# A change to a kernel

A Trainium2 kernel in Tile for eight cores. Each change is traced through the code before it is run; then its result is given, and at the end why.

## The inputs

From the reference program:

~~~python
kernel_name = 'mk_recurrent_d1_jaxref_r8_5aaa19'
_drawn_inputs = setup_float32
def setup_float32(seed: int=0):
    np.random.seed(seed)
    _w = jnp.asarray
    def _L0_attn_setup():
        import jax, jax.numpy as jnp
        import numpy as np
        KEY_DIM = 128
        SCALE = KEY_DIM ** (-0.5)
        key = jax.random.key(0)
        k1, k2, k3, k4 = jax.random.split(key, 4)
        B, S, E = (4, 256, 128)
        x = jax.random.normal(k1, (B, S, E), dtype=jnp.float32)
        WQ = jax.random.normal(k2, (KEY_DIM, E), dtype=jnp.float32) * E ** (-0.5)
        WK = jax.random.normal(k3, (KEY_DIM, E), dtype=jnp.float32) * E ** (-0.5)
        WV = jax.random.normal(k4, (KEY_DIM, E), dtype=jnp.float32) * E ** (-0.5)
        return {'x': x, 'WQ': WQ, 'WK': WK, 'WV': WV}
    _L0_attn_in = _L0_attn_setup()
    def _L0_ffn_setup():
        import jax, jax.numpy as jnp
        import numpy as np
        EPS = 1e-06
        N_EXPERTS = 8
        def _rms_norm(x, scale, eps=EPS):
            mean_sq = jnp.mean(x.astype(jnp.float32) ** 2, axis=-1, keepdims=True)
            s = scale.astype(jnp.float32) * jax.lax.rsqrt(mean_sq + eps)
            return x * s.astype(x.dtype)
        def _dist2(x, y):
            nx = jnp.sum(x ** 2, axis=-1)[..., :, None]
            ny = jnp.sum(y ** 2, axis=-1)[..., None, :]
            return nx + ny - 2.0 * (x @ y.T)
        key = jax.random.key(0)
        ks = jax.random.split(key, 5)
        dim, hidden, E = (128, 256, N_EXPERTS)
        x = jax.random.normal(ks[0], (4, 256, dim), dtype=jnp.float32)
        scale = jnp.ones((dim,), dtype=jnp.float32)
        centroids = jax.random.normal(ks[1], (E, dim), dtype=jnp.float32)
        up_w = jax.random.normal(ks[2], (E, dim, hidden * 2), dtype=jnp.float32) * dim ** (-0.5)
        down_w = jax.random.normal(ks[3], (E, hidden, dim), dtype=jnp.float32) * hidden ** (-0.5)
        return {'x': x, 'scale': scale, 'centroids': centroids, 'up_w': up_w, 'down_w': down_w}
    _L0_ffn_in = _L0_ffn_setup()
    _d = {'L0_attn_x': _L0_attn_in['x'], 'L0_attn_WQ': _L0_attn_in['WQ'], 'L0_attn_WK': _L0_attn_in['WK'], 'L0_attn_WV': _L0_attn_in['WV'], 'L0_ffn_scale': _L0_ffn_in['scale'], 'L0_ffn_centroids': _L0_ffn_in['centroids'], 'L0_ffn_up_w': _L0_ffn_in['up_w'], 'L0_ffn_down_w': _L0_ffn_in['down_w']}
    _x0 = _d['L0_attn_x']
    _d['L0_attn_x'] = jax.random.normal(jax.random.fold_in(jax.random.key(0), 1), (4, 512, 128), dtype=_x0.dtype)
    del _x0
    return _d
def setup_float32(seed=0):
    import zlib
    import numpy as np
    out = dict(_drawn_inputs(seed))
    spreads = {'L0_ffn_scale': (1.0, 0.2)}
    factors = {}
    for name, (base, spread) in spreads.items():
        noise = np.random.default_rng([zlib.crc32(name.encode()), seed]).standard_normal(out[name].shape)
        drawn = base * np.exp(spread * noise) if base else spread * noise
        out[name] = jnp.asarray(drawn.astype(out[name].dtype))
    for name, factor in factors.items():
        out[name] = (out[name] * factor).astype(out[name].dtype)
    return out
def setup_inputs():
    return {k: jnp.asarray(v).astype(jnp.bfloat16) for k, v in setup_float32(0).items()}
~~~

## The kernel

This version passes the check below.

~~~python
from contextlib import ExitStack
import concourse.bass as bass
import concourse.tile as tile
from concourse import mybir
from concourse.libnrt import PhysicalAddress
from concourse.replica_groups import get_dma_mask_from_physical
BF = mybir.dt.bfloat16
F32 = mybir.dt.float32
ALU = mybir.AluOpType
ACT = mybir.ActivationFunctionType
AX = mybir.AxisListType
NEG = -1.0e30
SCALE = 128.0 ** -0.5
def input_shard_spec():
    return {"L0_attn_x": (("core_a", "core_b"), None, None)}
def kernel(tc, ins, outs):
    nc = tc.nc
    x, out = ins["L0_attn_x"], outs[0]
    wq, wk, wv = ins["L0_attn_WQ"], ins["L0_attn_WK"], ins["L0_attn_WV"]
    scale, cent = ins["L0_ffn_scale"], ins["L0_ffn_centroids"]
    up, down = ins["L0_ffn_up_w"], ins["L0_ffn_down_w"]
    mm = nc.tensor.matmul
    dve, act, gp, pe = nc.vector, nc.scalar, nc.gpsimd, nc.tensor
    with ExitStack() as es:
        pool = es.enter_context(tc.sbuf_pool(name="sb", bufs=1))
        ps = es.enter_context(tc.psum_pool(name="ps", bufs=1))
        def sb(shape, dt, name):
            return pool.tile(shape, dt, name=name)
        def bank(tag, name, dt=F32):
            return ps.tile([128, 512 if dt == F32 else 1024], dt, name=name, tag=tag)
        def fl(ap):
            return ap.rearrange("p a b -> p (a b)")
        every = [sb([128, 8, 128], BF, f"every{i}") for i in range(2)]
        res = [sb([128, 128], BF, f"res{i}") for i in range(2)]
        with tc.manual_schedule():
            x_sb = sb([128, 4, 128], BF, "x_sb")
            cent_sb = sb([128, 128], BF, "cent_sb")
            sc_d = sb([128, 1], BF, "sc_d")
            wqk = sb([128, 2, 128], BF, "wqk")
            wv_sb = sb([128, 128], BF, "wv_sb")
            up_sb = sb([128, 8, 512], BF, "up_sb")
            dn_sb = sb([128, 8, 2, 128], BF, "dn_sb")
            one = sb([128, 128], BF, "one")
            dve.memset(one[:], 1.0)
            dve.memset(cent_sb[:], 0.0)
            nc.sync.dma_start(out=x_sb[:].rearrange("p (h q) e -> p h (q e)", q=2), in_=x.rearrange("b (h p q) e -> p (b h) (q e)", p=128, q=2))
            act.preload_act_table_set("natural_log_exp_and_others")
            act.dma_start(out=sc_d[:], in_=scale.rearrange("(d o) -> d o", o=1))
            nc.sync.dma_start(out=cent_sb[0:8, :], in_=cent[:, :])
            act.dma_start(out=wqk[:, 0, :], in_=wq[:, :])
            nc.sync.dma_start(out=wqk[:, 1, :], in_=wk[:, :])
            nc.sync.dma_start(out=up_sb[:, 0:4], in_=up[0:4].rearrange("e d h -> d e h"))
            nc.sync.dma_start(out=wv_sb[:], in_=wv[:, :])
            nc.sync.dma_start(out=up_sb[:, 4:8], in_=up[4:8].rearrange("e d h -> d e h"))
            nc.sync.dma_start(out=dn_sb[:], in_=down.rearrange("e (p k) d -> p e k d", k=2))
            zero = sb([128, 128], BF, "zero")
            dve.memset(zero[:], 0.0)
            cneg = sb([128, 128], BF, "cneg")
            dve.memset(cneg[:], -1.0 / 128)
            hneg = sb([128, 128], BF, "hneg")
            dve.memset(hneg[:], -0.5)
            eps = sb([128, 1], F32, "eps")
            dve.memset(eps[:], 1e-11)
            mhalf = sb([128, 2], F32, "mhalf")
            dve.memset(mhalf[:], -0.5)
            vpar = dve.partition_id() % 2
            ident = sb([128, 128], BF, "ident")
            gp.affine_select(out=ident[:], in_=one[:], pattern=[[1, 128]], compare_op=ALU.is_equal, fill=0.0, base=0, channel_multiplier=-1)
            mS = sb([128, 3, 128], BF, "mS")
            for k, op in ((0, ALU.is_gt), (1, ALU.is_ge)):
                gp.affine_select(out=mS[:, k], in_=zero[:], pattern=[[-1, 128]], compare_op=op, fill=NEG, base=0, channel_multiplier=1)
            cmat = sb([128, 128], BF, "cmat")
            gp.affine_select(out=cmat[:], in_=cneg[:], pattern=[[1, 128]], compare_op=ALU.not_equal, fill=1.0 - 1.0 / 128, base=0, channel_multiplier=-1)
            ident2 = sb([128, 128], BF, "ident2")
            gp.tensor_scalar(ident2[:], ident[:], 2.0, None, ALU.mult)
            scf = sb([128, 1], F32, "scf")
            gp.tensor_copy(scf[:], sc_d[:])
            own = lambda i: bass.ds(vpar + 2 * i, 1)
            xv = x_sb[:].rearrange("p (i q) d -> p i q d", q=2)
            warm_t = bank("P2", "warm")
            def warm(n, w=512, wt=None):
                for _ in range(n):
                    mm((wt or warm_t)[:, 0:w].rearrange("p (a b) -> p a b", b=128), lhsT=one[:], rhs=one[:].rearrange("p (a b) -> p a b", a=1).broadcast_to([128, w // 128, 128]), start=True, stop=True)
            warm(4)
            S = [bank(f"S{i}", f"S{i}") for i in range(2)]
            def prefill(i, q):
                c = 256 * i + 128 * q
                mm(S[i][:, c:c + 128], lhsT=ident[:], rhs=mS[:, 1 + q, :], start=(q == 0), stop=False, skip_group_check=True)
            xl = sb([128, 4, 128], BF, "xl")
            st = sb([128, 4, 6], F32, "st")
            mv = sb([128, 4, 2], F32, "mv")
            chl = sb([128, 2, 8], BF, "chl")
            ct = sb([128, 8], BF, "ct")
            sq = sb([128, 8], F32, "sq")
            shl = sb([128, 2, 8], BF, "shl")
            xoT = sb([128, 2, 128], BF, "xoT")
            cT = sb([128, 2, 8], BF, "cT")
            lnv = sb([128, 2], F32, "lnv")
            rr = sb([128, 2], F32, "rr")
            rp = sb([128, 2], F32, "rp")
            ve = sb([128, 4], F32, "ve")
            rs = sb([128, 4], F32, "rs")
            w2 = sb([128, 2, 8], F32, "w2")
            lg = sb([128, 2, 8], F32, "lg")
            lmax = sb([128, 2, 1], F32, "lmax")
            oh = sb([128, 2, 8], BF, "oh")
            xr = sb([128, 2, 128], BF, "xr")
            xn = sb([128, 4, 128], BF, "xn")
            xrT = sb([128, 2, 128], BF, "xrT")
            xnT = sb([128, 4, 128], BF, "xnT")
            wvT = sb([128, 128], BF, "wvT")
            A = sb([128, 128], BF, "A")
            M = sb([128, 2, 8, 128], BF, "M")
            xre = sb([128, 2, 8, 128], BF, "xre")
            zT = sb([128, 256], BF, "zT")
            nm = sb([128, 2], F32, "nm")
            def rstd(e, j0):
                gp.tensor_scalar(ve[:, j0:j0 + 2], mv[:, j0:j0 + 2, 1], 1e-5, None, ALU.add)
                gp.tensor_tensor(rs[:, j0:j0 + 2], ve[:, j0:j0 + 2], mhalf[:], ALU.pow)
            def rms(eng, i):
                eng.tensor_scalar(xr[:, i], xl[:, i], mv[:, i, 0:1], rr[:, i:i + 1], ALU.subtract, ALU.mult)
            dve.tensor_copy(mS[:, 2], mS[:, bass.ds(vpar, 1), :])
            dve.bn_stats(out=st[:, 0], in_=x_sb[:, own(0), :])
            dve.bn_stats(out=st[:, 1], in_=x_sb[:, own(1), :])
            dve.bn_aggr(out=mv[:, 0], in_=st[:, 0])
            dve.tensor_copy(xl[:, 0:2].rearrange("p i (q d) -> p i q d", q=1), xv[:, :, bass.ds(vpar, 1), :])
            prefill(0, 0)
            prefill(0, 1)
            warm(1, 512)
            p_c = bank("P0", "p_c", BF)
            pe.transpose(p_c[:, 0:8], cent_sb[:], ident[:, 0:8])
            p_c2 = bank("P4", "p_c2", BF)
            pe.transpose(p_c2[:, 0:8], cent_sb[:], ident[:, 0:8])
            act.activation(shl[:, 0], p_c2[:, 0:8], ACT.Square)
            act.copy(ct[:], p_c2[:, 0:8])
            dve.tensor_tensor(chl[:, 0], p_c[:, 0:8], sc_d[:].broadcast_to([128, 8]), ALU.mult)
            dve.bn_aggr(out=mv[:, 1], in_=st[:, 1])
            dve.scalar_tensor_tensor(chl[:, 1], p_c[:, 0:8], scf[:], chl[:, 0], ALU.mult, ALU.subtract)
            dve.tensor_tensor(sq[:], ct[:], ct[:], ALU.mult)
            dve.tensor_copy(xl[:, 2:4].rearrange("p i (q d) -> p i q d", q=1), xv[:, :, bass.ds(vpar * -1 + 1, 1), :])
            dve.tensor_tensor(shl[:, 1], sq[:], shl[:, 0], ALU.subtract)
            rstd(gp, 0)
            act.activation(lnv[:], mv[:, 0:2, 1], ACT.Ln, bias=eps[:], scale=1.0 + 1e-6)
            act.activation(rp[:], lnv[:], ACT.Exp, scale=0.5)
            warm(1, 384)
            p_x = bank("P1", "p_x", BF)
            for i in range(2):
                pe.transpose(p_x[:, 128 * i:128 * i + 128], xl[:, i], ident[:])
            p_m = bank("P5", "p_m")
            p_n = bank("P3", "p_n")
            for k in range(2):
                mm(p_m[:, 0:8], lhsT=cmat[:], rhs=chl[:, k], start=(k == 0), stop=(k == 1))
            prefill(1, 0)
            for k in range(2):
                mm(p_n[:, 0:8], lhsT=hneg[:], rhs=shl[:, k], start=(k == 0), stop=(k == 1))
            prefill(1, 1)
            warm(1, 128)
            p_a = bank("P4", "p_a")
            mm(p_a[:, 0:128], lhsT=wqk[:, 0], rhs=wqk[:, 1], start=True, stop=True)
            act.copy(fl(xoT[:]), p_x[:, 0:256])
            dve.tensor_copy(cT[:, 0], p_m[:, 0:8])
            dve.reciprocal(rr[:], rp[:])
            dve.tensor_tensor(cT[:, 1], p_m[:, 0:8], cT[:, 0], ALU.subtract)
            rms(dve, 0)
            dve.bn_stats(out=st[:, 2], in_=xl[:, 2])
            rms(gp, 1)
            p_l = bank("P5", "p_l")
            for i in range(2):
                for k in range(2):
                    mm(p_l[:, 8 * i:8 * i + 8], lhsT=xoT[:, i], rhs=cT[:, k], start=(k == 0), stop=(k == 1))
            warm(1, 128)
            for i in range(2):
                act.activation(w2[:, i], p_n[:, 0:8], ACT.Copy, scale=rp[:, i:i + 1])
            act.copy(A[:], p_a[:, 0:128])
            act.preload_act_table_set("exp_and_others")
            dve.tensor_tensor(lg[:], p_l[:, 0:16].rearrange("p (i e) -> p i e", i=2), w2[:], ALU.add)
            warm2 = bank("P0", "warm2")
            tiles = {"p_r": bank("P1", "p_r", BF), "S0": S[0], "S1": S[1]}
            warm(1, 128, warm2)
            pe.transpose(tiles["p_r"][:, 0:128], xr[:, 0], ident[:])
            warm(4, 128, warm2)
            def pt(name, dt=F32):
                if name not in tiles:
                    tiles[name] = bank(tags[name], name, dt)
                return tiles[name]
            tg = sb([128, 2, 2, 128], F32, "tg")
            ug = sb([128, 2, 2, 128], F32, "ug")
            ac = sb([128, 2, 2, 128], BF, "ac")
            ae = sb([128, 2, 2, 8, 128], BF, "ae")
            gf = sb([128, 2, 128], BF, "gf")
            o_sb = sb([128, 2, 128], BF, "o_sb")
            rsum = sb([128, 2], F32, "rsum")
            rinv = sb([128, 2], F32, "rinv")
            pr = sb([128, 2, 4, 128], BF, "pr")
            pT = sb([128, 2, 4, 128], BF, "pT")
            uT = sb([128, 2, 128], BF, "uT")
            engines = {"A": act, "D": dve, "G": gp, "P": pe}
            def copy(eng, dst, src, scale=None):
                if eng is act:
                    act.activation(dst, src, ACT.Copy, scale=1.0 if scale is None else scale)
                elif scale is None:
                    eng.tensor_copy(dst, src)
                else:
                    eng.tensor_scalar(dst, src, scale, None, ALU.mult)
            def bn(e, j):
                dve.bn_stats(out=st[:, j], in_=xl[:, j])
            def agg(e, j):
                dve.bn_aggr(out=mv[:, j], in_=st[:, j])
            def gate_max(e):
                dve.tensor_reduce(lmax[:, :, 0], lg[:], AX.X, ALU.max)
            def one_hot(e):
                dve.tensor_tensor(oh[:], lg[:], lmax[:].broadcast_to([128, 2, 8]), ALU.is_ge)
            def norm(e, j):
                e.tensor_scalar(xn[:, j], xl[:, j], mv[:, j, 0:1], rs[:, j:j + 1], ALU.subtract, ALU.mult)
            def norm_t(e, j):
                pe.transpose(pt("p_xo" if j < 2 else "p_xt", BF)[:, 128 * (j % 2):128 * (j % 2) + 128], xn[:, j], ident[:])
            def norm_tc(e, h):
                copy(e, xnT[:, h:4:2], pt("p_xt" if h else "p_xo")[:, 0:256].rearrange("p (j t) -> p j t", j=2))
            def rms_t(e, i):
                pe.transpose(pt("p_r")[:, 128 * i:128 * i + 128], xr[:, i], ident[:])
            def rms_tc(e, i):
                copy(e, xrT[:, i], pt("p_r")[:, 128 * i:128 * i + 128], scf[:])
            def mask(e, i, e0):
                for k in range(4):
                    pe.transpose(pt(f"pm{i}{e0}", BF)[:, 128 * k:128 * k + 128], oh[:, i, e0 + k:e0 + k + 1].broadcast_to([128, 128]), ident[:])
            def mask_c(e, i, e0):
                copy(e, fl(M[:, i, e0:e0 + 4]), pt(f"pm{i}{e0}")[:, 0:512])
            def masked_in(e, i, e0, n, psum=False):
                s_ = slice(e0, e0 + n)
                m = pt(f"pm{i}0")[:, 128 * e0:128 * (e0 + n)].rearrange("p (e t) -> p e t", e=n) if psum else M[:, i, s_]
                dve.tensor_tensor(xre[:, i, s_], xrT[:, i:i + 1].broadcast_to([128, n, 128]), m, ALU.mult)
            def up_proj(e, i, k, e0, n):
                h = pt(f"h{i}{k}")
                for x_ in range(e0, e0 + n):
                    for v in (1, 0):
                        mm(h[:, 128 * v:128 * v + 128], lhsT=up_sb[:, x_, 256 * v + k:256 * v + 256:2], rhs=xre[:, i, x_], start=(x_ == 0 and v == 1), stop=(x_ == 7), skip_group_check=True)
            def tanh_g(e, i, k):
                act.activation(tg[:, i, k], pt(f"h{i}{k}")[:, 128:256], ACT.Tanh, scale=0.5)
            def gate(e, i, k):
                dve.scalar_tensor_tensor(ug[:, i, k], tg[:, i, k], 1.0, pt(f"h{i}{k}")[:, 128:256], ALU.add, ALU.mult)
            def gated(e, i, k):
                dve.tensor_tensor(ac[:, i, k], ug[:, i, k], pt(f"h{i}{k}")[:, 0:128], ALU.mult)
            def masked_act(e, i, k, e0, n):
                e.tensor_tensor(ae[:, i, k, e0:e0 + n], ac[:, i, k:k + 1].broadcast_to([128, n, 128]), M[:, i, e0:e0 + n], ALU.mult)
            def skip_add(e, i):
                mm(pt(f"py{i}")[:, 0:128], lhsT=ident2[:], rhs=xn[:, i], start=True, stop=False, skip_group_check=True)
            left = [16, 16]
            def down_proj(e, i, k, e0, n):
                for x_ in range(e0, e0 + n):
                    left[i] -= 1
                    mm(pt(f"py{i}")[:, 0:128], lhsT=ae[:, i, k, x_], rhs=dn_sb[:, x_, k], start=False, stop=(left[i] == 0), skip_group_check=True)
            nk = (256, 512)
            def query(e):
                mm(pt("p_z")[:, 0:256].rearrange("p (i t) -> p i t", i=2), lhsT=A[:], rhs=xnT[:, 0:4:2], start=True, stop=True)
            def query_c(e):
                copy(e, zT[:], pt("p_z")[:, 0:256], SCALE)
            def scores(e, i):
                mm(S[i][:, 0:nk[i]], lhsT=zT[:, 128 * i:128 * i + 128], rhs=fl(xnT[:])[:, 0:nk[i]], start=False, stop=True, skip_group_check=True)
            def row_max(e, i):
                dve.tensor_reduce(nm[:, i:i + 1], S[i][:, 0:nk[i]], AX.X, ALU.max, negate=True)
            def softmax_exp(e, i):
                act.activation(fl(pr[:, i])[:, 0:nk[i]], S[i][:, 0:nk[i]], ACT.Exp, bias=nm[:, i:i + 1], accum_out=rsum[:, i:i + 1])
            def recip(e, i):
                dve.reciprocal(rinv[:, i:i + 1], rsum[:, i:i + 1])
            def prob_t(e, i):
                for j in range(2 * i + 2):
                    pe.transpose(pt(f"pp{i}", BF)[:, 128 * j:128 * j + 128], pr[:, i, j], ident[:])
            def prob_tc(e, i):
                copy(e, fl(pT[:, i])[:, 0:nk[i]], pt(f"pp{i}")[:, 0:nk[i]])
            def mix(e, i):
                for j in range(2 * i + 2):
                    mm(pt(f"pu{i}")[:, 0:128], lhsT=xn[:, (0, 2, 1, 3)[j]], rhs=pT[:, i, j], start=(j == 0), stop=(j == 2 * i + 1))
            def mix_c(e, i):
                copy(e, uT[:, i], pt(f"pu{i}")[:, 0:128])
            def value_t(e):
                pe.transpose(pt("p_wv", BF)[:, 0:128], wv_sb[:], ident[:])
            def value_tc(e):
                copy(e, wvT[:], pt("p_wv")[:, 0:128])
            def attend(e, i):
                mm(pt(f"po{i}")[:, 0:128], lhsT=uT[:, i], rhs=wvT[:], start=True, stop=True)
            def attend_c(e, i):
                copy(e, o_sb[:, i], pt(f"po{i}")[:, 0:128], rinv[:, i:i + 1])
            def silu(e, i):
                act.activation(gf[:, i], pt(f"py{i}")[:, 0:128], ACT.Silu, scale=0.5)
            def gate_out(e, i):
                dve.tensor_tensor(gf[:, i], gf[:, i], o_sb[:, i], ALU.mult)
            def add_x(e, i):
                dve.tensor_tensor(res[i][:], gf[:, i], xl[:, i], ALU.add)
            tags = dict(item.split(":") for item in """
                pm00:P0 pm04:P5 pm10:P4 pm14:P3 h01:P2 h00:P1 p_xo:P5 p_wv:P4 p_xt:P3 p_z:P5 h11:P4 py0:P3 py1:P2 h10:P5
                pp0:S0 pp1:S1 pu0:S0 po0:P4 pu1:S1 po1:S1
            """.split())
            order = """
                gate_max()D one_hot()D mask(0,0)P bn(3)D rms_tc(0)D mask(0,4)P agg(2)D rms_t(1)P agg(3)D mask(1,0)P mask(1,4)P
                mask_c(0,4)A masked_in(0,0,2,1)D up_proj(0,1,0,2)P norm(1)G mask_c(1,0)A rstd(2)G rms_tc(1)D mask_c(1,4)A
                norm(2)G masked_in(0,2,2,1)D up_proj(0,0,0,2)P norm(0)D masked_in(0,4,4)D norm_t(1)P up_proj(0,1,2,2)P
                norm(3)D norm_t(0)P up_proj(0,0,2,2)P mask_c(0,0)D value_t()P norm_tc(0)A up_proj(0,1,4,4)P masked_in(1,0,4)D
                value_tc()D norm_t(2)P tanh_g(0,1)A gate(0,1)D masked_in(1,4,4)D norm_t(3)P query()P up_proj(0,0,4,4)P
                query_c()A up_proj(1,1,0,4)P norm_tc(1)A gated(0,1)D scores(0)P skip_add(0)P scores(1)P masked_act(0,1,4,2)G
                tanh_g(0,0)A up_proj(1,1,4,4)P gate(0,0)D row_max(0)D softmax_exp(0)A row_max(1)D tanh_g(1,1)A softmax_exp(1)A
                gated(0,0)D skip_add(1)P up_proj(1,0,0,4)P prob_t(0)P up_proj(1,0,4,4)P gate(1,1)D recip(0)D
                masked_act(0,1,6,2)G prob_t(1)P prob_tc(0)A masked_act(0,1,0,4)D mix(0)P gated(1,1)D tanh_g(1,0)A
                masked_act(0,0,4,2)G masked_act(0,0,6,2)G masked_act(0,0,0,4)D mix_c(0)A down_proj(0,1,4,2)P
                down_proj(0,0,4,2)P down_proj(0,1,6,2)P recip(1)D down_proj(0,0,6,2)P silu_table()A attend(0)P
                masked_act(1,1,6,2)G gate(1,0)D down_proj(0,1,0,4)P prob_tc(1)D masked_act(1,1,4,2)G gated(1,0)D mix(1)P
                masked_act(1,1,0,4)D masked_act(1,0,0,4)D down_proj(0,0,0,4)P down_proj(1,1,0,4)P attend_c(0)D
                down_proj(1,1,6,2)P down_proj(1,0,0,4)P down_proj(1,1,4,2)P mix_c(1)A attend(1)P masked_act(1,0,6,2)D
                masked_act(1,0,4,2)G down_proj(1,0,6,2)P down_proj(1,0,4,2)P silu(0)A attend_c(1)A silu(1)A gate_out(0)D
                add_x(0)D gate_out(1)D add_x(1)D
            """
            def silu_table(e):
                act.preload_act_table(ACT.Silu)
            steps = {f.__name__: f for f in (rstd, silu_table, bn, agg, gate_max, one_hot, norm, norm_t, norm_tc, rms_t, rms_tc, mask, mask_c, masked_in, up_proj, tanh_g, gate, gated, masked_act, skip_add, down_proj, query, query_c, scores, row_max, softmax_exp, recip, prob_t, prob_tc, mix, mix_c, value_t, value_tc, attend, attend_c, silu, gate_out, add_x)}
            for item in order.split():
                name, rest = item.split("(")
                args, eng = rest.split(")")
                steps[name](engines[eng], *[int(a) for a in args.split(",") if a])
        ov = out.rearrange("b (i p q) e -> i p b (q e)", p=128, i=2)
        with tc.collective(replica_groups=[list(range(8))], shared_outs=[t[:] for t in every], sems=2) as cc:
            for arm in tc.SwitchCoreId([mybir.EngineType.Pool, mybir.EngineType.SP], n=128):
                lgc = arm.logical
                base = lgc - lgc % 8
                r = lgc % 8
                k = int(arm)
                chip = range(k - k % 8, k - k % 8 + 8)
                dst = [q for q in chip if PhysicalAddress.from_phys(q).to_logical() == base][0]
                pa = PhysicalAddress.from_phys(dst)
                mask = get_dma_mask_from_physical(k, dst)
                n = sum(bin(get_dma_mask_from_physical(q, dst)).count("1") for q in chip)
                for i in range(2):
                    cc.remote_dma(every[i][:, r, :], res[i][:], remote_sem=cc.sems[i], pid=pa.pnc, routing_id=pa.rid, dma_engine_mask=mask)
                if r == 0:
                    for i in range(2):
                        cc.wait_inc(cc.sems[i], n, acquire=[every[i][:]])
                        nc.sync.dma_start(out=ov[i], in_=every[i][:].rearrange("p (b q) e -> p b (q e)", b=4))
~~~

## The check

Each version is built for the chip and then run in the instruction-level simulator with its race detector on. The run must end, and the outputs must be finite and agree with the reference within bounds. A version can fail by a data race, a semaphore race, a deadlock, NaN or inf, wrong values, a read of memory that it has not written, or a refusal by the build. The simulator fills memory that was never written with NaN and refuses most reads of bytes that still belong to an earlier tile. Tile gives a tile its slot at its first write; tiles of one tag take their slots in the order in which the code first writes them, while other ready work may be reordered; a deadlock over slots is found when the kernel is built.

## Change 1, to the kernel above

~~~diff
--- before.py
+++ after.py
@@ -40,8 +40,10 @@
             wv_sb = sb([128, 128], BF, "wv_sb")
             up_sb = sb([128, 8, 512], BF, "up_sb")
             dn_sb = sb([128, 8, 2, 128], BF, "dn_sb")
-            one = sb([128, 128], BF, "one")
-            dve.memset(one[:], 1.0)
+            ones = sb([128, 512], BF, "ones")
+            dve.memset(ones[:, 0:128], 1.0)
+            dve.memset(ones[:, 128:512], 1.0)
+            one = ones[:, 0:128]
             dve.memset(cent_sb[:], 0.0)
             nc.sync.dma_start(out=x_sb[:].rearrange("p (h q) e -> p h (q e)", q=2), in_=x.rearrange("b (h p q) e -> p (b h) (q e)", p=128, q=2))
             act.preload_act_table_set("natural_log_exp_and_others")
@@ -49,14 +51,14 @@
             nc.sync.dma_start(out=cent_sb[0:8, :], in_=cent[:, :])
             act.dma_start(out=wqk[:, 0, :], in_=wq[:, :])
             nc.sync.dma_start(out=wqk[:, 1, :], in_=wk[:, :])
+            nc.sync.dma_start(out=wv_sb[:], in_=wv[:, :])
             nc.sync.dma_start(out=up_sb[:, 0:4], in_=up[0:4].rearrange("e d h -> d e h"))
-            nc.sync.dma_start(out=wv_sb[:], in_=wv[:, :])
             nc.sync.dma_start(out=up_sb[:, 4:8], in_=up[4:8].rearrange("e d h -> d e h"))
             nc.sync.dma_start(out=dn_sb[:], in_=down.rearrange("e (p k) d -> p e k d", k=2))
             zero = sb([128, 128], BF, "zero")
             dve.memset(zero[:], 0.0)
-            cneg = sb([128, 128], BF, "cneg")
-            dve.memset(cneg[:], -1.0 / 128)
+            mone = sb([128, 128], BF, "mone")
+            dve.memset(mone[:], -1.0)
             hneg = sb([128, 128], BF, "hneg")
             dve.memset(hneg[:], -0.5)
             eps = sb([128, 1], F32, "eps")
@@ -69,38 +71,40 @@
             mS = sb([128, 3, 128], BF, "mS")
             for k, op in ((0, ALU.is_gt), (1, ALU.is_ge)):
                 gp.affine_select(out=mS[:, k], in_=zero[:], pattern=[[-1, 128]], compare_op=op, fill=NEG, base=0, channel_multiplier=1)
-            cmat = sb([128, 128], BF, "cmat")
-            gp.affine_select(out=cmat[:], in_=cneg[:], pattern=[[1, 128]], compare_op=ALU.not_equal, fill=1.0 - 1.0 / 128, base=0, channel_multiplier=-1)
             ident2 = sb([128, 128], BF, "ident2")
             gp.tensor_scalar(ident2[:], ident[:], 2.0, None, ALU.mult)
             scf = sb([128, 1], F32, "scf")
             gp.tensor_copy(scf[:], sc_d[:])
             own = lambda i: bass.ds(vpar + 2 * i, 1)
             xv = x_sb[:].rearrange("p (i q) d -> p i q d", q=2)
-            warm_t = bank("P2", "warm")
-            def warm(n, w=512, wt=None):
+            fill_t = bank("P5", "fill")
+            def warm(n, w=512):
                 for _ in range(n):
-                    mm((wt or warm_t)[:, 0:w].rearrange("p (a b) -> p a b", b=128), lhsT=one[:], rhs=one[:].rearrange("p (a b) -> p a b", a=1).broadcast_to([128, w // 128, 128]), start=True, stop=True)
+                    mm(fill_t[:, 0:w], lhsT=one[:], rhs=ones[:, 0:w], start=True, stop=True)
             warm(4)
             S = [bank(f"S{i}", f"S{i}") for i in range(2)]
             def prefill(i, q):
                 c = 256 * i + 128 * q
                 mm(S[i][:, c:c + 128], lhsT=ident[:], rhs=mS[:, 1 + q, :], start=(q == 0), stop=False, skip_group_check=True)
+            for i in range(2):
+                prefill(i, 0)
+                prefill(i, 1)
             xl = sb([128, 4, 128], BF, "xl")
             st = sb([128, 4, 6], F32, "st")
             mv = sb([128, 4, 2], F32, "mv")
             chl = sb([128, 2, 8], BF, "chl")
-            ct = sb([128, 8], BF, "ct")
+            c2 = sb([128, 8], F32, "c2")
             sq = sb([128, 8], F32, "sq")
             shl = sb([128, 2, 8], BF, "shl")
             xoT = sb([128, 2, 128], BF, "xoT")
-            cT = sb([128, 2, 8], BF, "cT")
             lnv = sb([128, 2], F32, "lnv")
             rr = sb([128, 2], F32, "rr")
-            rp = sb([128, 2], F32, "rp")
+            nbx = sb([128, 2], F32, "nbx")
             ve = sb([128, 4], F32, "ve")
             rs = sb([128, 4], F32, "rs")
-            w2 = sb([128, 2, 8], F32, "w2")
+            nb = sb([128, 4], F32, "nb")
+            w2 = sb([128, 2, 2, 8], F32, "w2")
+            uw = sb([128, 2, 8], F32, "uw")
             lg = sb([128, 2, 8], F32, "lg")
             lmax = sb([128, 2, 1], F32, "lmax")
             oh = sb([128, 2, 8], BF, "oh")
@@ -110,75 +114,11 @@
             xnT = sb([128, 4, 128], BF, "xnT")
             wvT = sb([128, 128], BF, "wvT")
             A = sb([128, 128], BF, "A")
-            M = sb([128, 2, 8, 128], BF, "M")
+            M = sb([128, 2, 4, 128], BF, "M")
             xre = sb([128, 2, 8, 128], BF, "xre")
             zT = sb([128, 256], BF, "zT")
             nm = sb([128, 2], F32, "nm")
-            def rstd(e, j0):
-                gp.tensor_scalar(ve[:, j0:j0 + 2], mv[:, j0:j0 + 2, 1], 1e-5, None, ALU.add)
-                gp.tensor_tensor(rs[:, j0:j0 + 2], ve[:, j0:j0 + 2], mhalf[:], ALU.pow)
-            def rms(eng, i):
-                eng.tensor_scalar(xr[:, i], xl[:, i], mv[:, i, 0:1], rr[:, i:i + 1], ALU.subtract, ALU.mult)
-            dve.tensor_copy(mS[:, 2], mS[:, bass.ds(vpar, 1), :])
-            dve.bn_stats(out=st[:, 0], in_=x_sb[:, own(0), :])
-            dve.bn_stats(out=st[:, 1], in_=x_sb[:, own(1), :])
-            dve.bn_aggr(out=mv[:, 0], in_=st[:, 0])
-            dve.tensor_copy(xl[:, 0:2].rearrange("p i (q d) -> p i q d", q=1), xv[:, :, bass.ds(vpar, 1), :])
-            prefill(0, 0)
-            prefill(0, 1)
-            warm(1, 512)
-            p_c = bank("P0", "p_c", BF)
-            pe.transpose(p_c[:, 0:8], cent_sb[:], ident[:, 0:8])
-            p_c2 = bank("P4", "p_c2", BF)
-            pe.transpose(p_c2[:, 0:8], cent_sb[:], ident[:, 0:8])
-            act.activation(shl[:, 0], p_c2[:, 0:8], ACT.Square)
-            act.copy(ct[:], p_c2[:, 0:8])
-            dve.tensor_tensor(chl[:, 0], p_c[:, 0:8], sc_d[:].broadcast_to([128, 8]), ALU.mult)
-            dve.bn_aggr(out=mv[:, 1], in_=st[:, 1])
-            dve.scalar_tensor_tensor(chl[:, 1], p_c[:, 0:8], scf[:], chl[:, 0], ALU.mult, ALU.subtract)
-            dve.tensor_tensor(sq[:], ct[:], ct[:], ALU.mult)
-            dve.tensor_copy(xl[:, 2:4].rearrange("p i (q d) -> p i q d", q=1), xv[:, :, bass.ds(vpar * -1 + 1, 1), :])
-            dve.tensor_tensor(shl[:, 1], sq[:], shl[:, 0], ALU.subtract)
-            rstd(gp, 0)
-            act.activation(lnv[:], mv[:, 0:2, 1], ACT.Ln, bias=eps[:], scale=1.0 + 1e-6)
-            act.activation(rp[:], lnv[:], ACT.Exp, scale=0.5)
-            warm(1, 384)
-            p_x = bank("P1", "p_x", BF)
-            for i in range(2):
-                pe.transpose(p_x[:, 128 * i:128 * i + 128], xl[:, i], ident[:])
-            p_m = bank("P5", "p_m")
-            p_n = bank("P3", "p_n")
-            for k in range(2):
-                mm(p_m[:, 0:8], lhsT=cmat[:], rhs=chl[:, k], start=(k == 0), stop=(k == 1))
-            prefill(1, 0)
-            for k in range(2):
-                mm(p_n[:, 0:8], lhsT=hneg[:], rhs=shl[:, k], start=(k == 0), stop=(k == 1))
-            prefill(1, 1)
-            warm(1, 128)
-            p_a = bank("P4", "p_a")
-            mm(p_a[:, 0:128], lhsT=wqk[:, 0], rhs=wqk[:, 1], start=True, stop=True)
-            act.copy(fl(xoT[:]), p_x[:, 0:256])
-            dve.tensor_copy(cT[:, 0], p_m[:, 0:8])
-            dve.reciprocal(rr[:], rp[:])
-            dve.tensor_tensor(cT[:, 1], p_m[:, 0:8], cT[:, 0], ALU.subtract)
-            rms(dve, 0)
-            dve.bn_stats(out=st[:, 2], in_=xl[:, 2])
-            rms(gp, 1)
-            p_l = bank("P5", "p_l")
-            for i in range(2):
-                for k in range(2):
-                    mm(p_l[:, 8 * i:8 * i + 8], lhsT=xoT[:, i], rhs=cT[:, k], start=(k == 0), stop=(k == 1))
-            warm(1, 128)
-            for i in range(2):
-                act.activation(w2[:, i], p_n[:, 0:8], ACT.Copy, scale=rp[:, i:i + 1])
-            act.copy(A[:], p_a[:, 0:128])
-            act.preload_act_table_set("exp_and_others")
-            dve.tensor_tensor(lg[:], p_l[:, 0:16].rearrange("p (i e) -> p i e", i=2), w2[:], ALU.add)
-            warm2 = bank("P0", "warm2")
-            tiles = {"p_r": bank("P1", "p_r", BF), "S0": S[0], "S1": S[1]}
-            warm(1, 128, warm2)
-            pe.transpose(tiles["p_r"][:, 0:128], xr[:, 0], ident[:])
-            warm(4, 128, warm2)
+            tiles = {"S0": S[0], "S1": S[1]}
             def pt(name, dt=F32):
                 if name not in tiles:
                     tiles[name] = bank(tags[name], name, dt)
@@ -203,32 +143,95 @@
                 else:
                     eng.tensor_scalar(dst, src, scale, None, ALU.mult)
             def bn(e, j):
-                dve.bn_stats(out=st[:, j], in_=xl[:, j])
+                dve.bn_stats(out=st[:, j], in_=x_sb[:, own(j), :] if j < 2 else xl[:, j])
             def agg(e, j):
                 dve.bn_aggr(out=mv[:, j], in_=st[:, j])
+            def take(e, h):
+                dve.tensor_copy(xl[:, 2 * h:2 * h + 2].rearrange("p i (q d) -> p i q d", q=1), xv[:, :, bass.ds(vpar * -1 + 1 if h else vpar, 1), :])
+            def var_eps(e, h):
+                gp.tensor_scalar(ve[:, 2 * h:2 * h + 2], mv[:, 2 * h:2 * h + 2, 1], 1e-5, None, ALU.add)
+            def var_pow(e, h):
+                gp.tensor_tensor(rs[:, 2 * h:2 * h + 2], ve[:, 2 * h:2 * h + 2], mhalf[:], ALU.pow)
+            def rms_ln(e):
+                act.activation(lnv[:], mv[:, 0:2, 1], ACT.Ln, bias=eps[:], scale=1.0 + 1e-6)
+            def rms_exp(e):
+                act.activation(mv[:, 0:2, 1], lnv[:], ACT.Exp, scale=0.5)
+            def rms_inv(e):
+                if e is act:
+                    act.activation(rr[:], lnv[:], ACT.Exp, scale=-0.5)
+                else:
+                    dve.reciprocal(rr[:], mv[:, 0:2, 1])
+            def exp_table(e):
+                act.preload_act_table_set("exp_and_others")
+            def rms_bias(e):
+                dve.scalar_tensor_tensor(nbx[:], mv[:, 0:2, 0], -1.0, rr[:], ALU.mult, ALU.mult)
+            def norm_bias(e, h):
+                dve.scalar_tensor_tensor(nb[:, 2 * h:2 * h + 2], mv[:, 2 * h:2 * h + 2, 0], -1.0, rs[:, 2 * h:2 * h + 2], ALU.mult, ALU.mult)
+            def standardize(e, dst, j, r, b):
+                if e is act:
+                    act.activation(dst, xl[:, j], ACT.Identity, bias=b, scale=r)
+                else:
+                    e.tensor_scalar(dst, xl[:, j], mv[:, j, 0:1], r, ALU.subtract, ALU.mult)
+            def rms(e, i):
+                standardize(e, xr[:, i], i, rr[:, i:i + 1], nbx[:, i:i + 1])
+            def norm(e, j):
+                standardize(e, xn[:, j], j, rs[:, j:j + 1], nb[:, j:j + 1])
+            first = set()
+            def mm_part(tile, c, lhsT, rhs):
+                mm(pt(tile)[:, c:c + 8], lhsT=lhsT, rhs=rhs, start=tile not in first, stop=True, skip_group_check=True)
+                first.add(tile)
+            def cent_t(e, k):
+                pe.transpose(pt("p_c2" if k else "p_c", BF)[:, 0:8], cent_sb[:], ident[:, 0:8])
+            def cent_hi(e):
+                dve.tensor_tensor(chl[:, 0], pt("p_c")[:, 0:8], sc_d[:].broadcast_to([128, 8]), ALU.mult)
+            def cent_full(e):
+                dve.tensor_tensor(c2[:], pt("p_c")[:, 0:8], sc_d[:].broadcast_to([128, 8]), ALU.mult)
+            def cent_lo(e):
+                dve.tensor_tensor(chl[:, 1], c2[:], chl[:, 0], ALU.subtract)
+            def sq_hi(e):
+                act.activation(shl[:, 0], pt("p_c2")[:, 0:8], ACT.Square)
+            def sq_full(e):
+                act.activation(sq[:], pt("p_c2")[:, 0:8], ACT.Square)
+            def sq_lo(e):
+                e.tensor_tensor(shl[:, 1], sq[:], shl[:, 0], ALU.subtract)
+            def sum_mm(e, k):
+                mm_part("p_n", 0, mone[:], chl[:, k])
+            def norm_mm(e, k):
+                mm_part("p_n", 8, hneg[:], shl[:, k])
+            def x_t(e, i):
+                pe.transpose(pt("p_x", BF)[:, 128 * i:128 * i + 128], xl[:, i], ident[:])
+            def x_tc(e):
+                copy(e, fl(xoT[:]), pt("p_x")[:, 0:256])
+            def logit_mm(e, k):
+                for i in range(2):
+                    mm_part("p_l", 8 * i, xoT[:, i], chl[:, k])
+            def offsets(e):
+                dve.tensor_tensor(w2[:], pt("p_n")[:, 0:16].rearrange("p (o s e) -> p o s e", o=1, s=2).broadcast_to([128, 2, 2, 8]), mv[:, 0:2].rearrange("p i (s o) -> p i s o", o=1).broadcast_to([128, 2, 2, 8]), ALU.mult)
+            def offset(e):
+                dve.tensor_tensor(uw[:], w2[:, :, 0], w2[:, :, 1], ALU.add)
+            def logits(e):
+                dve.tensor_tensor(lg[:], pt("p_l")[:, 0:16].rearrange("p (i e) -> p i e", i=2), uw[:], ALU.add)
             def gate_max(e):
                 dve.tensor_reduce(lmax[:, :, 0], lg[:], AX.X, ALU.max)
             def one_hot(e):
                 dve.tensor_tensor(oh[:], lg[:], lmax[:].broadcast_to([128, 2, 8]), ALU.is_ge)
-            def norm(e, j):
-                e.tensor_scalar(xn[:, j], xl[:, j], mv[:, j, 0:1], rs[:, j:j + 1], ALU.subtract, ALU.mult)
             def norm_t(e, j):
                 pe.transpose(pt("p_xo" if j < 2 else "p_xt", BF)[:, 128 * (j % 2):128 * (j % 2) + 128], xn[:, j], ident[:])
             def norm_tc(e, h):
                 copy(e, xnT[:, h:4:2], pt("p_xt" if h else "p_xo")[:, 0:256].rearrange("p (j t) -> p j t", j=2))
             def rms_t(e, i):
-                pe.transpose(pt("p_r")[:, 128 * i:128 * i + 128], xr[:, i], ident[:])
+                pe.transpose(pt("p_r", BF)[:, 128 * i:128 * i + 128], xr[:, i], ident[:])
             def rms_tc(e, i):
                 copy(e, xrT[:, i], pt("p_r")[:, 128 * i:128 * i + 128], scf[:])
             def mask(e, i, e0):
-                for k in range(4):
-                    pe.transpose(pt(f"pm{i}{e0}", BF)[:, 128 * k:128 * k + 128], oh[:, i, e0 + k:e0 + k + 1].broadcast_to([128, 128]), ident[:])
-            def mask_c(e, i, e0):
-                copy(e, fl(M[:, i, e0:e0 + 4]), pt(f"pm{i}{e0}")[:, 0:512])
-            def masked_in(e, i, e0, n, psum=False):
-                s_ = slice(e0, e0 + n)
-                m = pt(f"pm{i}0")[:, 128 * e0:128 * (e0 + n)].rearrange("p (e t) -> p e t", e=n) if psum else M[:, i, s_]
-                dve.tensor_tensor(xre[:, i, s_], xrT[:, i:i + 1].broadcast_to([128, n, 128]), m, ALU.mult)
+                for x_ in range(e0, e0 + 4):
+                    pe.transpose(pt(f"pm{i}", BF)[:, 128 * x_:128 * x_ + 128], oh[:, i, x_:x_ + 1].broadcast_to([128, 128]), ident[:])
+            def mask_ps(i, e0, n):
+                return pt(f"pm{i}")[:, 128 * e0:128 * (e0 + n)].rearrange("p (e t) -> p e t", e=n)
+            def mask_c(e, i):
+                copy(e, fl(M[:, i]), pt(f"pm{i}")[:, 512:1024])
+            def masked_in(e, i, e0, n):
+                dve.tensor_tensor(xre[:, i, e0:e0 + n], xrT[:, i:i + 1].broadcast_to([128, n, 128]), mask_ps(i, e0, n), ALU.mult)
             def up_proj(e, i, k, e0, n):
                 h = pt(f"h{i}{k}")
                 for x_ in range(e0, e0 + n):
@@ -241,7 +244,7 @@
             def gated(e, i, k):
                 dve.tensor_tensor(ac[:, i, k], ug[:, i, k], pt(f"h{i}{k}")[:, 0:128], ALU.mult)
             def masked_act(e, i, k, e0, n):
-                e.tensor_tensor(ae[:, i, k, e0:e0 + n], ac[:, i, k:k + 1].broadcast_to([128, n, 128]), M[:, i, e0:e0 + n], ALU.mult)
+                e.tensor_tensor(ae[:, i, k, e0:e0 + n], ac[:, i, k:k + 1].broadcast_to([128, n, 128]), M[:, i, e0 - 4:e0 - 4 + n] if e0 >= 4 else mask_ps(i, e0, n), ALU.mult)
             def skip_add(e, i):
                 mm(pt(f"py{i}")[:, 0:128], lhsT=ident2[:], rhs=xn[:, i], start=True, stop=False, skip_group_check=True)
             left = [16, 16]
@@ -249,6 +252,12 @@
                 for x_ in range(e0, e0 + n):
                     left[i] -= 1
                     mm(pt(f"py{i}")[:, 0:128], lhsT=ae[:, i, k, x_], rhs=dn_sb[:, x_, k], start=False, stop=(left[i] == 0), skip_group_check=True)
+            def fill(e, w):
+                warm(1, w)
+            def qk(e):
+                mm(pt("p_a")[:, 0:128], lhsT=wqk[:, 0], rhs=wqk[:, 1], start=True, stop=True)
+            def qk_c(e):
+                copy(e, A[:], pt("p_a")[:, 0:128])
             nk = (256, 512)
             def query(e):
                 mm(pt("p_z")[:, 0:256].rearrange("p (i t) -> p i t", i=2), lhsT=A[:], rhs=xnT[:, 0:4:2], start=True, stop=True)
@@ -287,30 +296,34 @@
             def add_x(e, i):
                 dve.tensor_tensor(res[i][:], gf[:, i], xl[:, i], ALU.add)
             tags = dict(item.split(":") for item in """
-                pm00:P0 pm04:P5 pm10:P4 pm14:P3 h01:P2 h00:P1 p_xo:P5 p_wv:P4 p_xt:P3 p_z:P5 h11:P4 py0:P3 py1:P2 h10:P5
-                pp0:S0 pp1:S1 pu0:S0 po0:P4 pu1:S1 po1:S1
+                p_c:P0 p_c2:P1 p_x:P2 p_n:P3 p_a:P0 p_wv:P1 p_l:P4 p_r:P0 p_xo:P4 py1:P5 pm0:P3 pm1:P2 p_z:P4 h01:P1 p_xt:P4
+                h00:P0 h11:P4 pp0:S0 h10:P1 pp1:P0 pu0:S0 py0:S1 pu1:S0 po0:P3 po1:S0
             """.split())
             order = """
-                gate_max()D one_hot()D mask(0,0)P bn(3)D rms_tc(0)D mask(0,4)P agg(2)D rms_t(1)P agg(3)D mask(1,0)P mask(1,4)P
-                mask_c(0,4)A masked_in(0,0,2,1)D up_proj(0,1,0,2)P norm(1)G mask_c(1,0)A rstd(2)G rms_tc(1)D mask_c(1,4)A
-                norm(2)G masked_in(0,2,2,1)D up_proj(0,0,0,2)P norm(0)D masked_in(0,4,4)D norm_t(1)P up_proj(0,1,2,2)P
-                norm(3)D norm_t(0)P up_proj(0,0,2,2)P mask_c(0,0)D value_t()P norm_tc(0)A up_proj(0,1,4,4)P masked_in(1,0,4)D
-                value_tc()D norm_t(2)P tanh_g(0,1)A gate(0,1)D masked_in(1,4,4)D norm_t(3)P query()P up_proj(0,0,4,4)P
-                query_c()A up_proj(1,1,0,4)P norm_tc(1)A gated(0,1)D scores(0)P skip_add(0)P scores(1)P masked_act(0,1,4,2)G
-                tanh_g(0,0)A up_proj(1,1,4,4)P gate(0,0)D row_max(0)D softmax_exp(0)A row_max(1)D tanh_g(1,1)A softmax_exp(1)A
-                gated(0,0)D skip_add(1)P up_proj(1,0,0,4)P prob_t(0)P up_proj(1,0,4,4)P gate(1,1)D recip(0)D
-                masked_act(0,1,6,2)G prob_t(1)P prob_tc(0)A masked_act(0,1,0,4)D mix(0)P gated(1,1)D tanh_g(1,0)A
-                masked_act(0,0,4,2)G masked_act(0,0,6,2)G masked_act(0,0,0,4)D mix_c(0)A down_proj(0,1,4,2)P
-                down_proj(0,0,4,2)P down_proj(0,1,6,2)P recip(1)D down_proj(0,0,6,2)P silu_table()A attend(0)P
-                masked_act(1,1,6,2)G gate(1,0)D down_proj(0,1,0,4)P prob_tc(1)D masked_act(1,1,4,2)G gated(1,0)D mix(1)P
-                masked_act(1,1,0,4)D masked_act(1,0,0,4)D down_proj(0,0,0,4)P down_proj(1,1,0,4)P attend_c(0)D
-                down_proj(1,1,6,2)P down_proj(1,0,0,4)P down_proj(1,1,4,2)P mix_c(1)A attend(1)P masked_act(1,0,6,2)D
-                masked_act(1,0,4,2)G down_proj(1,0,6,2)P down_proj(1,0,4,2)P silu(0)A attend_c(1)A silu(1)A gate_out(0)D
+                fill(224)P cent_t(0)P bn(0)D cent_t(1)P bn(1)D take(0)D fill(224)P x_t(0)P x_t(1)P sq_hi()A sq_full()A agg(1)D
+                agg(0)D cent_hi()D rms_ln()A cent_full()D take(1)D norm_mm(0)P sum_mm(0)P sq_lo()D var_eps(0)G fill(256)P
+                norm_mm(1)P rms_exp()A cent_lo()D sum_mm(1)P bn(3)D qk()P bn(2)D x_tc()A offsets()D agg(2)D var_pow(0)G
+                rms_inv()A rms_bias()D qk_c()A offset()D fill(32)P value_t()P rms(1)G rms(0)A norm_bias(0)D norm(1)A norm(0)A
+                logit_mm(0)P logit_mm(1)P logits()D fill(512)P fill(32)P rms_t(0)P agg(3)D norm_t(1)P exp_table()A var_eps(1)G
+                var_pow(1)G norm_t(0)P gate_max()D one_hot()D skip_add(1)P mask(0,0)P rms_tc(0)D rms_t(1)P value_tc()D
+                norm_tc(0)D masked_in(0,0,2)D masked_in(0,2,2)D mask(1,0)P norm_bias(1)D mask(1,4)P query()P norm(3)D
+                rms_tc(1)D norm(2)G query_c()A up_proj(0,1,0,2)P mask(0,4)P masked_in(0,4,4)D mask_c(0)D mask_c(1)A
+                up_proj(0,1,2,2)P norm_t(3)P up_proj(0,0,0,2)P norm_t(2)P up_proj(0,0,2,2)P up_proj(0,1,4,4)P
+                masked_in(1,0,4)D norm_tc(1)A scores(0)P scores(1)P tanh_g(0,1)A masked_in(1,4,4)D row_max(0)D softmax_exp(0)A
+                gate(0,1)D row_max(1)D up_proj(0,0,4,4)P gated(0,1)D up_proj(1,1,0,4)P masked_act(0,1,4,2)G tanh_g(0,0)A
+                gate(0,0)D softmax_exp(1)A recip(0)D up_proj(1,1,4,4)P gated(0,0)D masked_act(0,1,0,4)D recip(1)D tanh_g(1,1)A
+                prob_t(0)P gate(1,1)D prob_tc(0)A up_proj(1,0,0,4)P masked_act(0,0,6,2)G prob_t(1)P prob_tc(1)A
+                up_proj(1,0,4,4)P mix(0)P skip_add(0)P tanh_g(1,0)A masked_act(0,1,6,2)D down_proj(0,1,6,2)P mix_c(0)A
+                gated(1,1)D masked_act(0,0,0,4)D masked_act(0,0,4,2)G silu_table()A masked_act(1,1,6,2)D down_proj(0,1,4,2)P
+                down_proj(0,0,6,2)P gate(1,0)D down_proj(0,0,4,2)P mix(1)P masked_act(1,1,0,4)D down_proj(1,1,6,2)P attend(0)P
+                gated(1,0)D mix_c(1)D down_proj(0,1,0,4)P masked_act(1,1,4,2)G down_proj(1,1,4,2)P down_proj(0,0,0,4)P
+                masked_act(1,0,0,4)D masked_act(1,0,4,2)D masked_act(1,0,6,2)G attend_c(0)A attend(1)P down_proj(1,1,0,4)P
+                attend_c(1)D down_proj(1,0,6,2)P silu(0)A down_proj(1,0,4,2)P gate_out(0)D down_proj(1,0,0,4)P silu(1)A
                 add_x(0)D gate_out(1)D add_x(1)D
             """
             def silu_table(e):
                 act.preload_act_table(ACT.Silu)
-            steps = {f.__name__: f for f in (rstd, silu_table, bn, agg, gate_max, one_hot, norm, norm_t, norm_tc, rms_t, rms_tc, mask, mask_c, masked_in, up_proj, tanh_g, gate, gated, masked_act, skip_add, down_proj, query, query_c, scores, row_max, softmax_exp, recip, prob_t, prob_tc, mix, mix_c, value_t, value_tc, attend, attend_c, silu, gate_out, add_x)}
+            steps = {f.__name__: f for f in (bn, agg, take, var_eps, var_pow, rms_ln, rms_exp, rms_inv, exp_table, rms_bias, norm_bias, standardize, rms, norm, cent_t, cent_hi, cent_full, cent_lo, sq_hi, sq_full, sq_lo, sum_mm, norm_mm, x_t, x_tc, logit_mm, offsets, offset, logits, gate_max, one_hot, norm_t, norm_tc, rms_t, rms_tc, mask, mask_c, masked_in, up_proj, tanh_g, gate, gated, masked_act, skip_add, down_proj, fill, qk, qk_c, query, query_c, scores, row_max, softmax_exp, recip, prob_t, prob_tc, mix, mix_c, value_t, value_tc, attend, attend_c, silu, gate_out, add_x, silu_table)}
             for item in order.split():
                 name, rest = item.split("(")
                 args, eng = rest.split(")")
~~~

### Trace

1. Hunks in order.
 - `one` becomes a slice of `ones` [128,512], written by two memsets.
 - The `wv_sb` DMA moves ahead of the first half of `up_sb`.
 - `cneg` is replaced by `mone` (-1.0), and `cmat` is removed.
 - The warm tile becomes `fill_t` on tag P5, and `warm` reads `ones[:, 0:w]`.
 - All four `prefill` calls move up, directly after the definition of `prefill`.
 - `ct`, `cT` and `rp` go. `c2`, `nbx`, `nb` and `uw` come in, and `w2` grows to [128,2,2,8].
 - `M` shrinks to [128,2,4,128].
 - The straight-line prologue, from `def rstd` to the last `warm(4, 128, warm2)`, is deleted. Its work is turned into steps such as `take`, `var_eps`, `cent_t`, `sum_mm` and `logits`.
 - `mask`, `mask_c`, `masked_in` and `masked_act` use one pm bank per row block, with `masked_act` reading experts 0–3 from PSUM.
 - `tags`, `order` and `steps` are rewritten.

2. `ones`. `dve.memset(ones[:, 0:128], 1.0)` and `dve.memset(ones[:, 128:512], 1.0)` cover all 512 columns before `warm(4)`. `ident` reads `one[:]`, which is columns 0:128. Each fill writes at most 512 fp32 columns, which is one bank. Closed by those two memsets.

3. PSUM tag turnover, tile by tile, with the last access of the old tile against the first write of the new one.
 - P0: `p_c` ends at `cent_full`, before `qk`. `p_a` ends at `qk_c`, before `rms_t(0)`. `p_r` ends at `rms_tc(1)`, before `up_proj(0,0,0,2)`. `h00` ends at `gated(0,0)`, before `prob_t(1)`.
 - P1: `p_c2` ends at `sq_full`, then `value_t`. `value_tc` precedes `up_proj(0,1,0,2)`. `gated(0,1)` precedes `up_proj(1,0,0,4)`.
 - P2: `x_tc` precedes `mask(1,0)`.
 - P3: `offsets` precedes `mask(0,0)`. `masked_act(0,0,0,4)` is the last reader of `pm0` and precedes `attend(0)`.
 - P4: `logits`, then `norm_t(1)`; `norm_tc(0)`, then `query`; `query_c`, then `norm_t(3)`; `norm_tc(1)`, then `up_proj(1,1,0,4)`.
 - P5: the last fill precedes `skip_add(1)`.
 - S0: `softmax_exp(0)`, `prob_t(0)`, `prob_tc(0)`, `mix(0)`, `mix_c(0)`, `mix(1)`, `mix_c(1)`, `attend(1)`.
 - S1: `softmax_exp(1)` precedes `skip_add(0)`.

 No old tile is touched after its successor's first write, so the listed turnovers contain no slot cycle.

4. Do the split accumulation groups in `p_n` lose a partial sum? `norm_mm(0)` is the first use, so `start` is true; it clears the bank's bits and writes columns 8:16. `sum_mm(0)` has `start` false on columns 0:8, where the bits are clear, so it overwrites. `norm_mm(1)` and `sum_mm(1)` then add. In `p_l`, i=0 starts, i=1 overwrites columns 8:16, and k=1 adds to both. This is the idiom the Trainium skill's PSUM page allows: `first_mm` only on the first matmul in the bank, with disjoint columns. The values hold.

5. Does the routing algebra survive the loss of `cmat`? `offsets` multiplies `p_n` columns 0:8 (minus the sum of the scaled centroid) by the mean, and columns 8:16 (minus half its norm) by `mv[:, i, 1]`. `rms_exp` has replaced that slot with the RMS value. `var_eps(0)` reads the old variance earlier in code order, so the tracked write-after-read protects it. The result is x·c − mean·Σc − rp·|c|²/2, the same score as before.

6. The mask copies. `mask_c` copies columns 512:1024 of the pm bank (experts 4–7) into `M[:, i]`, 512 elements each side. `masked_act` with e0=4 or 6 reads `M` at 0 or 2. All five GpSimd `masked_act` calls have e0 ≥ 4, so GpSimd reads no PSUM. The PSUM forms (e0=0) are all on D.

7. The moved prefill. `mm(S[i][:, c:c + 128], lhsT=ident[:], rhs=mS[:, 1 + q, :], start=(q == 0), ...)`. For q=0 the operand is `mS[:, 1]`; for q=1 it is `mS[:, 2]`. Who writes these? The affine_select loop runs `for k, op in ((0, ALU.is_gt), (1, ALU.is_ge))`, so it writes `mS[:, 0]` and `mS[:, 1]` only. In the version before, slot 2 came from `dve.tensor_copy(mS[:, 2], mS[:, bass.ds(vpar, 1), :])`, which chose the mask by core parity.

8. Does that copy reappear? The deleted prologue holds it as a removed line. Among the added lines, `take` copies from `xv` into `xl`, `bn` reads `x_sb`, and `standardize` writes `xr` or `xn`; no added line names `mS`. The unchanged lines between hunks (`eps`, `mhalf`, `vpar`, `ident`) do not name it either, and no step in `order` can write it. So 128 columns by 128 partitions of `mS` (256 bytes per partition) have no writer anywhere.

9. What follows. `mS` has its slot from the affine_select writes, so its third block is an allocated but unwritten region, which the simulator fills with NaN. `prefill(0, 1)` reads it as the moving operand on every core, regardless of parity. Its products would put NaN into S0 columns 128:256; `prefill(1, 1)` would do the same to S1 columns 384:512. `scores` adds with `start=False`, so it would not clear them, and `softmax_exp` would carry NaN on. The read itself comes first.

10. Remaining places, briefly. `rms_bias` precedes `rms(0)A`, and `norm_bias(0)` precedes `norm(1)A` and `norm(0)A`, so `nbx` and `nb` are written before those reads. `skip_add(1)` reads `xn[:, 1]` after `norm(1)`. `skip_add(0)` starts `py0` before the first `down_proj(0,...)`. Counts in `left`: each i gets 16 matmuls (k 0 and 1, eight experts). The collective section is unchanged.

11. Weighing. Tag order, accumulation bits, routing algebra and engine operands hold. One fault is certain on every schedule: `prefill(i, 1)` reads `mS[:, 2]`, whose only writer was deleted. It is met early, ahead of any NaN reaching a score or an output. The forecast is therefore a read of never-written memory, with NaN in the scores as its consequence if the read itself is let through.

Verdict before the run: it reads memory that it has not written, or goes out of bounds (chance of passing: 3 in 100).

### Result

The version read memory that it had not written, or went out of bounds.

~~~text
concourse.bass_interp.WorkerFailure: Worker process crashed during simulation: 1 (exit code 1), 2 (exit code 1), 3 (exit code 1), 4 (exit code 1), 5 (exit code 1), 6 (exit code 1), 7 (exit code 1), 8 (exit code 1)
Worker 1 raised RuntimeError: Attempt to read data for sbuf tensor mS_141 (id: 24) accessed memory that's uninitialized
(The other workers' errors are in this exception's `raised`, and on stderr.)
~~~

## Trying a fix

Steps 7 to 9 found this fault: the message's `mS_141` is the tile `mS`, whose slot 2 lost its only writer and is read by `prefill(i, 1)`. The parity copy must return ahead of the moved `prefill` calls and after the affine_select loop.

~~~diff
--- before.py
+++ after.py
@@ -84,4 +84,5 @@
             warm(4)
             S = [bank(f"S{i}", f"S{i}") for i in range(2)]
+            dve.tensor_copy(mS[:, 2], mS[:, bass.ds(vpar, 1), :])
             def prefill(i, q):
                 c = 256 * i + 128 * q
~~~

The copy writes all 128 columns of slot 2 before either `prefill(i, 1)` in code order, from slots 0 and 1, which are both written by then. It waits only for GpSimd selects fed by earlier memsets, so it closes no cycle and takes no space. The remaining risk is a fault in the rewritten steps or a value error that the early stop hid; the turnovers, `start` flags and score algebra recount cleanly. Chance of passing: 88 in 100.

The patched version passed the check.

The pass confirms that the missing writer was the fault. No other fault tripped the check, though the patched version was not run on a chip. The patch cures it: slot 2 again holds the mask chosen by parity. It keeps the hoisted `prefill` calls, and between engines it adds only the waits of the true dependences; the Vector work written after the copy queues behind it. The copy could also stand between `def prefill` and the loop that calls it.

## Why change 1 failed

The rule comes from the check's text: a version can fail by a read of memory that it has not written; a write to one block of a tile does not cover another. Before the change, the copy into `mS[:, 2]` stood ahead of both `prefill(i, 1)` calls.

A chip would be harmed too (not run): the matmul would feed whatever SBUF held there into S0 columns 128:256 and S1 columns 384:512, and `scores` accumulates on those with `start=False`, so the attention mask would be arbitrary.

The trace in hindsight. The forecast of the failing version was right. Steps 7 and 8 decided it and hold: the operand was taken as `mS[:, 2]`, the affine_select loop was counted to two blocks, and the deleted copy was searched for among the added lines. One detail of step 5 is false: columns 8:16 of `p_n` hold minus half the squared norm of the unscaled centroid, because `shl` is made from `p_c2` before any scale, so the `c` in `|c|²` is not the scaled one in `x·c`. The old code made `shl` from the unscaled centroid too, so the conclusion that the score is unchanged stands.

The first result settles that the unwritten read is met before any NaN reaches an output. The failing version had already passed its build, and so the search for a slot deadlock; its run ended at that read and left the rest of the execution open. The pass of the patched version then bears out what steps 3 to 6 concluded, as far as this check tests it: the build found no slot deadlock over the new tags, and the split accumulation groups, the routing algebra and the mask copies gave outputs within bounds.

To carry over. When a straight-line prologue is dissolved into named steps, list every buffer slice the deleted lines wrote and, for each one that is still read, find its new writer before the first read; a tensor whose other slices are written can still hide one that is not.
